# A change to a kernel

A Trainium2 kernel in Tile. Each change is traced through the code before it is run; then its result is given, and at the end why.

## The inputs

From the reference program:

~~~python
kernel_name = 'mk_xattn_ffn_d2_seqx_r4_4a0068'
~~~

The reference program's inputs, by name, type and shape:

~~~text
x: float32 [16, 256, 256]
ctx_1024: float32 [16, 256, 256]
mask_Bx1xSxS2_ik1: int32 [16, 1, 256, 256]
L0_xattn_W_out: float32 [256, 256]
L0_xattn_b_out: float32 [256]
L0_ffn_w1: float32 [1024, 256]
L0_ffn_b1: float32 [1024]
L0_ffn_w2: float32 [256, 1024]
L0_ffn_b2: float32 [256]
L1_xattn_Wq: float32 [256, 256]
L1_xattn_bq: float32 [256]
L1_xattn_Wk: float32 [256, 256]
L1_xattn_bk: float32 [256]
L1_xattn_Wv: float32 [256, 256]
L1_xattn_bv: float32 [256]
L1_xattn_Wo: float32 [256, 256]
L1_xattn_bo: float32 [256]
L1_ffn_Wfc_s: float32 [256, 1024]
L1_ffn_bfc_s: float32 [1024]
L1_ffn_Wproj_s: float32 [1024, 256]
L1_ffn_bproj_s: float32 [256]
L1_ffn_Wr: float32 [256, 8]
L1_ffn_Wfc: float32 [8, 256, 1024]
L1_ffn_bfc: float32 [8, 1024]
L1_ffn_Wproj: float32 [8, 1024, 256]
L1_ffn_bproj: float32 [8, 256]
~~~

## The kernel

This version passes the check below. Parts that the changes do not touch are left out, as marked.

~~~python
from contextlib import ExitStack
import concourse.bass as bass
import concourse.tile as tile
from concourse import bass_isa, mybir
from concourse._compat import with_exitstack
from concourse.masks import make_identity
F32 = mybir.dt.float32
BF16 = mybir.dt.bfloat16
I32 = mybir.dt.int32
U32 = mybir.dt.uint32
AF = mybir.ActivationFunctionType
ALU = mybir.AluOpType
AX = mybir.AxisListType
PSUM = bass.MemoryType.PSUM
DRAM = bass.MemoryType.DRAM
P = 128
LN_EPS = 1e-5
Q_EPS = 1e-8
MAGIC = 12582912.0
MASKED = -(2.0**62) * 1.359375
@with_exitstack
def tile_kernel(ctx: ExitStack, tc: tile.TileContext, io: dict, out: bass.AP):
    nc = tc.nc
    x_d, ctx_d, mask_d = io["x"], io["ctx_1024"], io["mask_Bx1xSxS2_ik1"]
    B, S, D = x_d.shape
    H, HD = 16, 16
    DC = D // P
    QT = S // P
    NT = B * QT
    F = io["L0_ffn_w1"].shape[0]
    FC = F // P
    NE = io["L1_ffn_Wr"].shape[1]
    TB = 4
    NB = NT // TB
    BPB = TB // QT
    TOPK = 6
    scale = 1.0 / float(D) ** 0.5
    big = ctx.enter_context(tc.tile_pool(name="big", bufs=1))
    const = ctx.enter_context(tc.tile_pool(name="const", bufs=1))
    small = ctx.enter_context(tc.tile_pool(name="small", bufs=4))
    until_moe = ctx.enter_context(ExitStack())
    early = until_moe.enter_context(tc.tile_pool(name="early", bufs=1, side="right"))
    kx = until_moe.enter_context(tc.tile_pool(name="kx", bufs=3, side="right"))
    dram = ctx.enter_context(tc.tile_pool(name="dram", bufs=1, space=DRAM))
    x = big.tile([P, NT, D], F32, tag="x", name="x")
    def load_x(b0, b1):
        for b in range(b0, min(b1, B)):
            nc.sync.dma_start(
                x[:, b * QT : (b + 1) * QT, :], x_d[b].rearrange("(t p) d -> p t d", p=P)
            )
    load_x(0, 1)
    ident = const.tile([P, P], F32, name="ident")
    make_identity(nc, ident)
    ones16 = const.tile([P, P], BF16, name="ones16")
    nc.vector.memset(ones16, 1.0)
    ident16 = const.tile([P, P], BF16, name="ident16")
    nc.vector.tensor_copy(ident16, ident)
    ones = const.tile([P, P], F32, name="ones")
    nc.vector.memset(ones, 1.0)
    ST = 256
    MT = (2 * NT * P) // ST + NE - 1
    woutT = early.tile([P, DC, D], F32, name="woutT")
    w1T = early.tile([P, DC, F], BF16, name="w1T")
    w2T = early.tile([P, FC, D], BF16, name="w2T")
    sw1 = early.tile([P, FC], F32, name="sw1")
    def ln_stats(mv, t):
        st = small.tile([P, 6], F32, tag="bn", name=f"bn_{t}")
        nc.vector.bn_stats(st, x[:, t, :])
        nc.vector.bn_aggr(mv[:, t, :], st)
    def ln_rstd(rstd, mv, t0, n, who):
        ve = small.tile([P, n], F32, tag="ve", name=f"ve_{who}_{t0}")
        nc.vector.tensor_scalar(ve, mv[:, t0 : t0 + n, 1], LN_EPS, None, ALU.add)
        sq = small.tile([P, n], F32, tag="sq", name=f"sq_{who}_{t0}")
        nc.scalar.activation(sq, ve, AF.Sqrt)
        r = small.tile([P, n], F32, tag="r0", name=f"r0_{who}_{t0}")
        nc.vector.reciprocal(r, sq)
        u = small.tile([P, n], F32, tag="r1", name=f"r1_{who}_{t0}")
        nc.vector.tensor_mul(u, r, r)
        nc.vector.tensor_mul(u, u, ve)
        nc.vector.tensor_scalar(u, u, -0.5, 1.5, ALU.mult, ALU.add)
        nc.vector.tensor_mul(rstd[:, t0 : t0 + n], r, u)
    def ln_apply(dst, mv, rstd, t):
        nc.vector.tensor_scalar(
            dst, x[:, t, :], mv[:, t, 0:1], rstd[:, t : t + 1], ALU.subtract, ALU.mult
        )
    def new_stats(who):
        mv = const.tile([P, NT, 2], F32, tag="mv_" + who, name="mv_" + who)
        rstd = const.tile([P, NT], F32, tag="rstd_" + who, name="rstd_" + who)
        return mv, rstd
# ... lines 90 to 93 left out
    rmax1 = early.tile([P, NT], F32, name="rmax1")
    wkq = early.tile([P, DC, D], F32, name="wkq")
    wvo = early.tile([P, DC, D], F32, name="wvo")
    bkq = early.tile([P, DC], F32, name="bkq")
    kbq = early.tile([P, DC], F32, name="kbq")
    bvo3 = early.tile([P, D], BF16, name="bvo3")
    csum = early.tile([P, DC, B], F32, name="csum")
    with tc.tile_pool(name="pa", bufs=2) as pa, tc.tile_pool(
        name="ps_w", bufs=3, space=PSUM
    ) as ps_w, tc.tile_pool(name="ps_o", bufs=1, space=PSUM) as ps_o, tc.tile_pool(
        name="ps_m", bufs=1, space=PSUM
    ) as ps_m, tc.manual_schedule(engines={mybir.EngineType.PE}):
        def mtile(shape, name, dtype=F32):
            return ps_m.tile(shape, dtype, tag="m", name=name)
        def columns():
            bt = mtile([P, n_rows], "bt")
            nc.tensor.transpose(bt, brows, ident[:n_rows, :n_rows])
            nc.vector.tensor_copy(bcol, bt)
            yield
        def prep_wout():
            wraw = pa.tile([P, DC, D], F32, tag="wout", bufs=1, name="wout_raw")
            nc.gpsimd.dma_start(wraw, io["L0_xattn_W_out"].rearrange("(c p) d -> p c d", p=P))
            yield
            for ec in range(DC):
                tp = mtile([P, DC, P], f"wo_t{ec}")
                for dc in range(DC):
                    nc.tensor.transpose(tp[:, dc, :], wraw[:, ec, dc * P : (dc + 1) * P], ident)
                nc.scalar.copy(woutT[:, :, ec * P : (ec + 1) * P], tp)
                yield
        def quant_weight(w_d, wT, s, who):
            n_out, n_in = w_d.shape
            oc_n, ic_n = n_out // P, n_in // P
            w = pa.tile([P, oc_n, n_in], F32, tag="wraw", bufs=1, name="w_" + who)
# ... lines 127 to 130 left out
            r = small.tile([P, oc_n], F32, tag="wr" + who, bufs=1, name="r_" + who)
            nc.vector.reciprocal(r, s)
            q = pa.tile([P, oc_n, n_in], BF16, tag="wq", bufs=1, name="q_" + who)
# ... lines 134 to 150 left out
        sw2 = early.tile([P, DC], F32, name="sw2")
        def turned(w, wT, who):
            for ec in range(DC):
                tp = mtile([P, DC, P], f"{who}_t{ec}")
                for c in range(DC):
                    nc.tensor.transpose(tp[:, c, :], w[:, c, ec * P : (ec + 1) * P], ident)
                nc.scalar.copy(wT[:, ec, :], tp.rearrange("p c q -> p (c q)"))
                yield
# ... lines 159 to 184 left out
        def pair_weights():
            wT = [
                pa.tile([P, DC, D], F32, tag="turned", bufs=2, name=f"turned{i}") for i in range(2)
# ... lines 188 to 193 left out
            wvT = pa.tile([P, DC, D], F32, tag="turned", bufs=2, name="turned2")
# ... lines 195 to 197 left out
            for ec in range(DC):
                bvb = pa.tile([P, P], F32, tag="dg", bufs=1, name=f"bvb{ec}")
# ... lines 200 to 203 left out
            left = pa.tile([P, D], F32, tag="bvo", bufs=1, name="bvo")
            nc.vector.tensor_tensor(left, pw, bo_row, ALU.add)
            nc.vector.memset(bvo3, 0.0)
            for i in range(3):
                part = pa.tile([P, D], BF16, tag="bvo_part", bufs=1, name=f"bvo_part{i}")
# ... lines 209 to 213 left out
        def background():
            yield from prep_wout()
            yield from columns()
            yield from quant_weight(io["L0_ffn_w1"], w1T, sw1, "w1")
            yield from quant_weight(io["L0_ffn_w2"], w2T, sw2, "w2")
            yield from pair_weights()
        def stats0(b0, b1):
            t0, t1 = b0 * QT, b1 * QT
            for t in range(t0, t1):
                ln_stats(mv0, t)
            ln_rstd(rstd0, mv0, t0, t1 - t0, "0")
            nc.vector.tensor_scalar(rstd0[:, t0:t1], rstd0[:, t0:t1], scale, None, ALU.mult)
        G = H // 4
        HP = 32
        cxps = [pa.tile([P, QT, H, HP], F32, tag=f"cxp{i}", bufs=1, name=f"cxp{i}") for i in range(4)]
        qps = [pa.tile([P, QT, H, HP], F32, tag=f"qp{i}", bufs=1, name=f"qp{i}") for i in range(2)]
# ... lines 230 to 247 left out
        def clear_slots(j0, j1, after):
            with tc.issue_after(after):
                for j in range(j0, min(j1, MT)):
                    nc.gpsimd.dma_start(
                        xs_d[j * ST : (j + 1) * ST, :].rearrange("(t p) d -> p t d", p=P), zero
                    )
        seqs = {}
        def prep(b):
            cx = pa.tile([P, QT, D], F32, tag="cx", bufs=2, name=f"cx{b}")
            nc.sync.dma_start(cx, ctx_d[b].rearrange("(t p) d -> p t d", p=P))
            mi = pa.tile([P, QT, S], I32, tag="mi", name=f"mi{b}")
# ... lines 259 to 265 left out
            mb = pa.tile([P, QT, S], BF16, tag="mb", bufs=3, name=f"mb{b}")
# ... lines 267 to 278 left out
            kT = pa.tile([P, G, S], F32, tag="kT", bufs=3, name=f"kT{b}")
            qT = pa.tile([P, G, S], F32, tag="qT", name=f"qT{b}")
            mbT = pa.tile([P, QT, S], BF16, tag="mbT", bufs=3, name=f"mbT{b}")
            mx = small.tile([P, QT, H], F32, tag="mx", name=f"mx{b}")
# ... lines 283 to 299 left out
        def largest(b, r):
            pr = seqs[b]
            qt, gp = divmod(r, 2)
            sps = [ps_w.tile([P, 2, 2, S], F32, tag="w", name=f"sp{b}_{r}_{j}") for j in range(2)]
# ... lines 304 to 313 left out
            for j in range(4):
                for g in range(2):
                    h = 4 * (2 * gp + g) + j
                    junk = pa.tile([P, S], BF16, tag="junk", name=f"junk{b}_{r}_{h}")
# ... lines 318 to 327 left out
        def shift(b):
            pr = seqs[b]
            with tc.high_priority():
                nc.vector.tensor_scalar(
                    pr["qp"][:, :, :, HD], pr["mx"], -1.0, None, ALU.mult
                )
            pr["qTa"] = pa.tile([P, G, S], F32, tag="qTa", name=f"qTa{b}")
            turn(pr["qTa"], pr["qp"], 0, f"qTa0_{b}")
            yield
            turn(pr["qTa"], pr["qp"], 2, f"qTa2_{b}")
            yield
        def weights(b, g, pTs):
            pr = seqs[b]
            tps = [ps_w.tile([P, 2, QT, S], F32, tag="w", name=f"st{b}_{g}_{i}") for i in range(2)]
# ... lines 342 to 362 left out
            for i in range(2):
                pT = pa.tile([P, 2, QT, S], F32, tag="pT", bufs=4, name=f"pT{b}_{g}_{i}")
# ... lines 365 to 367 left out
        def values(b, g, pTs):
            pr = seqs[b]
            if g == 0:
                pr["oT"] = pa.tile([P, G, S], F32, tag="oT", name=f"oT{b}")
            if g % 2 == 0:
                pr["o"] = ps_o.tile([P, 2, S], F32, tag="o", name=f"o{b}_{g}")
# ... lines 374 to 385 left out
        def finish(b):
            pr = seqs.pop(b)
            o = pa.tile([P, QT, H, HD], F32, tag="o", name=f"on{b}")
            for t in range(QT):
# ... lines 390 to 396 left out
                ri = small.tile([P, H], F32, tag="ri", name=f"ri{b}_{t}")
# ... lines 398 to 414 left out
            onT = pa.tile([P, DC, QT, P], F32, tag="onT", name=f"onT{b}")
# ... lines 416 to 427 left out
                nc.vector.tensor_tensor(xb, pp, xb, ALU.add)
            for t in range(QT):
                ln_stats(mv1, b * QT + t)
            nc.vector.tensor_reduce(
                rmax1[:, b * QT : (b + 1) * QT], xb, axis=AX.X, op=ALU.max
            )
            yield
        def piece(gen):
            if gen is not None:
                next(gen, None)
        stats0(0, 1)
        first_prep = prep(0)
        piece(first_prep)
        load_x(1, 2)
        stats0(1, 2)
        for _ in first_prep:
            pass
        first_prep = prep(1)
        for r in range(4):
            largest(0, r)
            piece(first_prep)
        piece(first_prep)
        load_x(2, 5)
        vecs = [
            (io["L0_ffn_b1"], FC),
            (io["L0_ffn_b2"], DC),
            (io["L1_xattn_bq"], DC),
            (io["L1_xattn_bk"], DC),
            (io["L1_xattn_bv"], DC),
            (io["L1_ffn_bfc_s"], FC),
        ]
        n_rows = sum(n for _, n in vecs)
        brows = early.tile([n_rows, P], F32, name="brows")
        at, cols = 0, []
        for v_d, n in vecs:
            nc.sync.dma_start(brows[at : at + n, :], v_d.rearrange("(r q) -> r q", q=P))
            cols.append(at)
            at += n
        bcol = const.tile([P, n_rows], F32, name="bcol")
        C_B1, C_B2, C_BQ, C_BK, C_BV, C_BFS = cols
        def row_bcast(name):
            t = early.tile([P, D], F32, name="row_" + name)
            nc.sync.dma_start(t, io[name].partition_broadcast(P))
            return t
        bout_row = row_bcast("L0_xattn_b_out")
        bo_row = row_bcast("L1_xattn_bo")
        def load_w(name, eng):
            t = early.tile([P, DC, D], F32, name="w_" + name)
            eng.dma_start(t, io[name].rearrange("(c p) e -> p c e", p=P))
            return t
        wk = load_w("L1_xattn_Wk", nc.sync)
        wv = load_w("L1_xattn_Wv", nc.sync)
        wq = load_w("L1_xattn_Wq", nc.gpsimd)
        wo = load_w("L1_xattn_Wo", nc.gpsimd)
        wr = early.tile([P, DC, NE], F32, name="wr")
        nc.gpsimd.dma_start(wr, io["L1_ffn_Wr"].rearrange("(c p) e -> p c e", p=P))
        bproj = const.tile([NE + 1, D], F32, name="bproj")
        nc.gpsimd.dma_start(bproj[:NE, :], io["L1_ffn_bproj"])
        nc.gpsimd.dma_start(
            bproj[NE : NE + 1, :], io["L1_ffn_bproj_s"].rearrange("(o d) -> o d", o=1)
        )
        zsel = early.tile([P, 2 * B - 1], F32, name="zsel")
        nc.vector.memset(zsel, 0.0)
        nc.vector.memset(zsel[:, B - 1 : B], 1.0 / D)
        avg = early.tile([B, B], F32, name="avg")
        nc.vector.memset(avg, 1.0 / B)
        iota_l = early.tile([B, S], F32, name="iota_l")
        nc.gpsimd.iota(
            iota_l, pattern=[[1, S]], base=0, channel_multiplier=0, allow_small_or_imprecise_dtypes=True
        )
        iota_j = const.tile([P, MT], F32, name="iota_j")
        nc.gpsimd.iota(
            iota_j, pattern=[[1, MT]], base=0, channel_multiplier=0, allow_small_or_imprecise_dtypes=True
        )
        before = const.tile([P, P], F32, name="before")
        nc.gpsimd.memset(before, 1.0)
        nc.gpsimd.affine_select(
            out=before, in_=before, pattern=[[1, P]], compare_op=ALU.is_gt, fill=0.0, base=0, channel_multiplier=-1
        )
        XW = D + 2
        xs_d = dram.tile([MT * ST, XW], F32, name="xs_d")
        ys_d = dram.tile([2 * (NT * P + ST), D], F32, name="ys_d")
        iota_e = const.tile([P, NE], F32, name="iota_e")
        nc.gpsimd.iota(
            iota_e, pattern=[[1, NE]], base=0, channel_multiplier=0, allow_small_or_imprecise_dtypes=True
        )
        iota_p = const.tile([NE, 1], F32, name="iota_p")
        nc.gpsimd.iota(
            iota_p, pattern=[[0, 1]], base=0, channel_multiplier=1, allow_small_or_imprecise_dtypes=True
        )
        bfc8 = const.tile([NE, F], F32, name="bfc8")
        nc.gpsimd.dma_start(bfc8, io["L1_ffn_bfc"])
        zero = early.tile([P, ST // P, XW], F32, name="zero")
        nc.gpsimd.memset(zero, 0.0)
        nc.gpsimd.iota(
            zero[:, :, 0],
            pattern=[[2 * P, ST // P]],
            base=2 * NT * P,
            channel_multiplier=2,
            allow_small_or_imprecise_dtypes=True,
        )
        rest = background()
        piece(rest)
        stats0(2, 5)
        load_x(5, 9)
        for _ in shift(0):
            pass
        largest(1, 0)
        pend = None
        for b in range(B + 1):
            nxt = prep(b + 2) if b + 2 < B else None
            fin = finish(b - 1) if b > 0 else None
            shf = shift(b + 1) if b + 1 < B else None
            for r in range(4):
                n = 4 * b + r + 5
                jobs = [(nxt, nxt, nxt), (nxt, fin, fin), (nxt, fin, fin), (rest, shf, shf)][r]
                if n < 4 * B:
                    largest(*divmod(n, 4))
                piece(jobs[0])
                if pend is not None:
                    values(*pend)
                piece(jobs[1])
                pend = (b, r, []) if b < B else None
                wts = weights(*pend) if b < B else None
                piece(wts)
                piece(jobs[2])
                piece(wts)
                if r % 2 == 0:
                    piece(rest)
                if r == 0 and b % 4 == 0 and b + 5 < B:
                    stats0(b + 5, min(b + 9, B))
                    load_x(b + 9, b + 13)
        for _ in rest:
            pass
    def all_max(dst, src, who):
        nc.gpsimd.partition_all_reduce(dst, src, P, bass_isa.ReduceOp.max)
    sc = ctx.enter_context(tc.tile_pool(name="sc", bufs=1))
    gp = until_moe.enter_context(tc.tile_pool(name="gp", bufs=1, side="right"))
    cTs = [
        (kx if b < 4 else gp).tile([P, QT * XW], F32, tag=f"cT{b}", bufs=1, name=f"cT{b}")[:, : DC * S].rearrange(
            "p (c s) -> p c s", c=DC
        )
        for b in range(B)
    ]
    EARLY_V = 2
    until_keys = ctx.enter_context(ExitStack())
    gq = until_keys.enter_context(tc.tile_pool(name="gq", bufs=1, side="right"))
    gT = gq.tile([P, B, DC, S], F32, name="gT")
    with tc.tile_pool(name="pb", bufs=2) as pb, tc.tile_pool(
        name="ps_h", bufs=2, space=PSUM
    ) as ps_h, tc.tile_pool(name="ps_b", bufs=2, space=PSUM) as ps_b, tc.tile_pool(
        name="ps_y", bufs=2, space=PSUM
    ) as ps_y:
        ln_rstd(rstd1, mv1, 0, NT, "1")
        g0 = sc.tile([P, NT], F32, name="g0")
        nc.vector.tensor_tensor(g0, rmax1, mv1[:, :, 0], ALU.subtract)
        nc.vector.tensor_mul(g0, g0, rstd1)
        g1 = sc.tile([P, 1], F32, name="g1")
        nc.vector.tensor_reduce(g1, g0, axis=AX.X, op=ALU.max)
        s_in = sc.tile([P, 1], F32, name="s_in")
        all_max(s_in, g1, "in")
        nc.vector.tensor_scalar(s_in, s_in, Q_EPS, 1.0 / 255.0, ALU.max, ALU.mult)
        r_in = sc.tile([P, 1], F32, name="r_in")
        nc.vector.reciprocal(r_in, s_in)
        s1 = sc.tile([P, FC], F32, name="s1")
        nc.vector.tensor_scalar(s1, sw1, s_in, None, ALU.mult)
        bq1 = sc.tile([P, FC], F32, name="bq1")
        nc.vector.reciprocal(bq1, s1)
        nc.vector.tensor_mul(bq1, bq1, bcol[:, C_B1 : C_B1 + FC])
        nc.vector.tensor_scalar(bq1, bq1, MAGIC, MAGIC, ALU.add, ALU.subtract)
        nc.vector.tensor_mul(bq1, bq1, s1)
        rq = sc.tile([P, NT], F32, name="rq")
        nc.vector.tensor_scalar(rq, rstd1, r_in, None, ALU.mult)
        qT = pb.tile([P, DC, NT * P], BF16, tag="qT", bufs=1, name="qT")
        hmax = sc.tile([P, FC, NB], F32, name="hmax")
        def first(blk, ph, fc):
            for c in range(DC):
                nc.tensor.matmul(
                    ph,
                    w1T[:, c, fc * P : (fc + 1) * P],
                    qT[:, c, blk * 512 : (blk + 1) * 512],
                    start=(c == 0),
                    stop=(c == DC - 1),
                )
        def keys1(b):
            cx = kx.tile([P, QT, D], F32, tag="cx", name=f"ck{b}")
            nc.sync.dma_start(cx, ctx_d[b].rearrange("(t p) d -> p t d", p=P))
            tp = ps_b.tile([P, DC, QT, P], F32, tag="b", name=f"ctp{b}")
            for c in range(DC):
                for t in range(QT):
                    nc.tensor.transpose(tp[:, c, t, :], cx[:, t, c * P : (c + 1) * P], ident)
            cT = cTs[b]
            for c in range(DC):
                nc.scalar.activation(
                    cT[:, c, ::-1],
                    tp[:, c].rearrange("p t q -> p (t q)"),
                    AF.Copy,
                    accum_out=csum[:, c, b : b + 1],
                )
            pk = ps_b.tile([P, DC, S], F32, tag="b", name=f"pk{b}")
            for oc in range(DC):
                for ic in range(DC):
                    nc.tensor.matmul(
                        pk[:, oc, :],
                        wkq[:, ic, oc * P : (oc + 1) * P],
                        cT[:, ic, :],
                        start=(ic == 0),
                        stop=(ic == DC - 1),
                    )
            for oc in range(DC):
                nc.scalar.activation(
                    gT[:, b, oc, ::-1], pk[:, oc, :], AF.Identity, bias=bkq[:, oc : oc + 1]
                )
        def values1(b, pool, tag):
            pv = pool.tile([P, QT, D], F32, tag=tag, name=f"pv{b}")
            for t in range(QT):
                nc.tensor.matmul(pv[:, t, :], ones16[:65, :], bvo3[:65, :], start=True, stop=False)
                for c in range(DC):
                    nc.tensor.matmul(
                        pv[:, t, :],
                        cTs[b][:, c, t * P : (t + 1) * P],
                        wvo[:, c, :],
                        start=False,
                        stop=(c == DC - 1),
                    )
            nc.scalar.copy(cTs[b], pv)
        keyed = iter(range(B))
        for _ in range(2):
            keys1(next(keyed))
        for b in range(EARLY_V):
            values1(b, ps_b, "b")
        for blk in range(NB):
            qi = pb.tile([P, TB, D], BF16, tag="qi", name=f"qi{blk}")
            for i in range(TB):
                t = blk * TB + i
                u = pb.tile([P, D], F32, tag="u", bufs=4, name=f"u{t}")
                ln_apply(u, mv1, rq, t)
                nc.vector.tensor_scalar(u, u, MAGIC, MAGIC, ALU.add, ALU.max)
                nc.vector.tensor_scalar(qi[:, i, :], u, MAGIC, 255.0, ALU.subtract, ALU.min)
            for c in range(DC):
                tp = ps_b.tile([P, TB, P], BF16, tag="b", name=f"qtp{blk}_{c}")
                for i in range(TB):
                    nc.tensor.transpose(tp[:, i, :], qi[:, i, c * P : (c + 1) * P], ident16)
                nc.scalar.copy(
                    qT[:, c, blk * 512 : (blk + 1) * 512], tp.rearrange("p i q -> p (i q)")
                )
            for f0 in range(0, FC, 2):
                ph = ps_h.tile([P, 2, 512], F32, tag="h", name=f"ph1_{blk}_{f0}")
                for f in range(2):
                    first(blk, ph[:, f, :], f0 + f)
                nc.vector.tensor_reduce(
                    hmax[:, f0 : f0 + 2, blk], ph, axis=AX.X, op=ALU.max
                )
                if f0 == 2 or (f0 == 6 and blk % 2 == 0):
                    keys1(next(keyed))
        for b in keyed:
            keys1(b)
        m1 = sc.tile([P, FC], F32, name="m1")
        nc.vector.tensor_reduce(m1, hmax, axis=AX.X, op=ALU.max)
        nc.vector.tensor_mul(m1, m1, s1)
        nc.vector.tensor_tensor(m1, m1, bq1, ALU.add)
        m2 = sc.tile([P, 1], F32, name="m2")
        nc.vector.tensor_reduce(m2, m1, axis=AX.X, op=ALU.max)
        s_h = sc.tile([P, 1], F32, name="s_h")
        all_max(s_h, m2, "h")
        nc.vector.tensor_scalar(s_h, s_h, Q_EPS, 1.0 / 255.0, ALU.max, ALU.mult)
        r_h = sc.tile([P, 1], F32, name="r_h")
        nc.vector.reciprocal(r_h, s_h)
        a1 = sc.tile([P, FC], F32, name="a1")
        nc.vector.tensor_scalar(a1, s1, r_h, None, ALU.mult)
        c1 = sc.tile([P, FC], F32, name="c1")
        nc.vector.tensor_scalar(c1, bq1, r_h, None, ALU.mult)
        s2 = sc.tile([P, DC], F32, name="s2")
        nc.vector.tensor_scalar(s2, sw2, s_h, None, ALU.mult)
        bq2 = sc.tile([P, DC], F32, name="bq2")
        nc.vector.reciprocal(bq2, s2)
        nc.vector.tensor_mul(bq2, bq2, bcol[:, C_B2 : C_B2 + DC])
        nc.vector.tensor_scalar(bq2, bq2, MAGIC, MAGIC, ALU.add, ALU.subtract)
        nc.vector.tensor_mul(bq2, bq2, s2)
        def hidden(blk, hq, f0):
            ph = ps_h.tile([P, 2, 512], F32, tag="h", name=f"ph2_{blk}_{f0}")
            for f in range(2):
                fc = f0 + f
                first(blk, ph[:, f, :], fc)
                h32 = pb.tile([P, 512], F32, tag="h32", bufs=4, name=f"h32_{blk}_{fc}")
                nc.scalar.activation(
                    h32,
                    ph[:, f, :],
                    AF.Relu,
                    bias=c1[:, fc : fc + 1],
                    scale=a1[:, fc : fc + 1],
                )
                nc.vector.tensor_scalar(hq[:, fc, :], h32, MAGIC, MAGIC, ALU.add, ALU.subtract)
        def second(blk, hq):
            yT = pb.tile([P, DC, 512], F32, tag="yT", name=f"yT{blk}")
            for c in range(DC):
                py = ps_y.tile([P, 512], F32, tag="y", name=f"py{blk}_{c}")
                for fc in range(FC):
                    nc.tensor.matmul(
                        py,
                        w2T[:, fc, c * P : (c + 1) * P],
                        hq[:, fc, :],
                        start=(fc == 0),
                        stop=(fc == FC - 1),
                    )
                nc.scalar.activation(
                    yT[:, c, :], py, AF.Identity, bias=bq2[:, c : c + 1], scale=s2[:, c : c + 1]
                )
                yield
            for i0 in range(0, TB, 2):
                t = blk * TB + i0
                tp = ps_b.tile([P, 2, D], F32, tag="b", name=f"ytp{blk}_{i0}")
                for i in range(2):
                    for c in range(DC):
                        nc.tensor.transpose(
                            tp[:, i, c * P : (c + 1) * P],
                            yT[:, c, (i0 + i) * P : (i0 + i + 1) * P],
                            ident,
                        )
                nc.vector.tensor_tensor(x[:, t : t + 2, :], tp, x[:, t : t + 2, :], ALU.add)
                for i in range(2):
                    ln_stats(mv2, t + i)
                if i0 + 2 == TB:
                    ln_rstd(rstd2, mv2, blk * TB, TB, "2")
                yield
        pend = None
        for blk in range(NB + 1):
            hq = pb.tile([P, FC, 512], BF16, tag="hq", name=f"hq{blk}") if blk < NB else None
            for f0 in range(0, FC, 2):
                if blk < NB:
                    hidden(blk, hq, f0)
                if pend is not None:
                    next(pend, None)
            pend = second(blk, hq) if blk < NB else None
    sw = ctx.enter_context(tc.tile_pool(name="sw", bufs=1))
    def load_expert(e):
        fc_d = io["L1_ffn_Wfc_s"] if e < 0 else io["L1_ffn_Wfc"][e]
        pj_d = io["L1_ffn_Wproj_s"] if e < 0 else io["L1_ffn_Wproj"][e]
        wf = sw.tile([P, DC, F], F32, tag="wf", name=f"wf{e}")
        nc.sync.dma_start(wf, fc_d.rearrange("(c p) f -> p c f", p=P))
        wp = sw.tile([P, FC, D], F32, tag="wp", name=f"wp{e}")
        nc.sync.dma_start(wp, pj_d.rearrange("(c p) d -> p c d", p=P))
        return wf, wp
    shared_w = load_expert(-1)
    W = S + P
    md = dram.tile([B, P, W], F32, name="md")
    banks = ctx.enter_context(ExitStack())
    ps_c = banks.enter_context(tc.tile_pool(name="ps_c", bufs=3, space=PSUM))
    ps_d = banks.enter_context(tc.tile_pool(name="ps_d", bufs=2, space=PSUM))
    ps_r = banks.enter_context(tc.tile_pool(name="ps_r", bufs=1, space=PSUM))
    pr = ps_r.tile([B, S], F32, tag="r", name="pr")
    with tc.tile_pool(name="pc", bufs=2) as pc:
        def diagonals(b, skew):
            nc.tensor.matmul(
                pr, zsel[:, B - 1 - b : 2 * B - 1 - b], skew, start=(b == 0), stop=(b == B - 1)
            )
        queue = []
        for blk in range(NB):
            xn = pc.tile([P, TB, D], F32, tag="xn", name=f"xn2_{blk}")
            for i in range(TB):
                ln_apply(xn[:, i, :], mv2, rstd2, blk * TB + i)
            q = pc.tile([P, DC, BPB, W], F32, tag="q", name=f"q{blk}")
            for c in range(DC):
                tp = ps_c.tile([P, BPB, QT, P], F32, tag="c", name=f"x2tp{blk}_{c}")
                for i in range(TB):
                    nc.tensor.transpose(
                        tp[:, i // QT, i % QT, :], xn[:, i, c * P : (c + 1) * P], ident
                    )
                nc.vector.tensor_copy(
                    q[:, c, :, :S], tp.rearrange("p b t q -> p b (t q)")
                )
                nc.scalar.copy(q[:, c, :, S:], tp[:, :, 0, :])
            for i in range(BPB):
                b = blk * BPB + i
                pm = ps_d.tile([P, S], F32, tag="d", name=f"pm{b}")
                n = 0
                for j in range(QT):
                    for c in range(DC):
                        nc.tensor.matmul(
                            pm,
                            gT[:, b, c, j * P : (j + 1) * P],
                            q[:, c, i, j * P : j * P + S],
                            start=(n == 0),
                            stop=(n == QT * DC - 1),
                        )
                        n += 1
                m = pc.tile([P, W], F32, tag="m", bufs=3, name=f"m{b}")
                nc.vector.tensor_copy(m[:, :S], pm)
                nc.scalar.copy(m[:, S:], pm[:, :P])
                nc.sync.dma_start(md[b], m)
                skew = pc.tile([P, S], F32, tag="skew", bufs=5, name=f"skew{b}")
                src = md[b]
                nc.sync.dma_start(skew, bass.AP(src.tensor, src.offset, [[W + 1, P], [1, S]]))
                queue.append((b, skew))
            while len(queue) > 3:
                diagonals(*queue.pop(0))
        for args in queue:
            diagonals(*args)
        for b in range(EARLY_V, B):
            values1(b, ps_c, "c")
    until_keys.close()
    with tc.tile_pool(name="pt", bufs=1) as pc:
        r = pc.tile([B, S], F32, tag="r", bufs=1, name="r")
        pk = ps_d.tile([B, 1], F32, tag="d", name="pconst")
        bkb = pc.tile([P, DC, B], F32, name="bkb")
        for c in range(DC):
            nc.vector.tensor_scalar(
                bkb[:, c, :],
                bcol[:, C_BK + c : C_BK + c + 1].to_broadcast([P, B]),
                float(S),
                None,
                ALU.mult,
            )
        for c in range(DC):
            nc.tensor.matmul(
                pk, csum[:, c, :], kbq[:, c : c + 1], start=(c == 0), stop=False
            )
        for c in range(DC):
            nc.tensor.matmul(
                pk,
                bkb[:, c, :],
                bcol[:, C_BQ + c : C_BQ + c + 1],
                start=False,
                stop=(c == DC - 1),
            )
        kconst = pc.tile([B, 1], F32, name="kconst")
        nc.vector.tensor_scalar(kconst, pk, 1.0 / D, None, ALU.mult)
        nc.vector.tensor_scalar(r, pr, kconst, None, ALU.add)
        pm = ps_r.tile([B, S], F32, tag="r", name="pmean")
        nc.tensor.matmul(pm, avg, r, start=True, stop=True)
        mean = pc.tile([B, S], F32, tag="mean", bufs=1, name="mean")
        nc.vector.tensor_copy(mean, pm)
        top = pc.tile([B, 8], F32, tag="top", bufs=1, name="top")
        nc.vector.max(top, mean)
        idx = pc.tile([B, 8], U32, tag="idx", bufs=1, name="idx")
        nc.vector.max_index(idx, top, mean)
        idf = pc.tile([B, 8], F32, tag="idf", bufs=1, name="idf")
        nc.vector.tensor_copy(idf, idx)
        sel = pc.tile([B, S], F32, tag="sel", bufs=1, name="sel")
        nc.vector.tensor_scalar(sel, iota_l, idf[:, 0:1], None, ALU.is_equal)
        for k in range(1, TOPK):
            nc.vector.scalar_tensor_tensor(
                sel, iota_l, idf[:, k : k + 1], sel, ALU.is_equal, ALU.add
            )
        off = pc.tile([B, S], F32, tag="off", bufs=1, name="off")
        nc.vector.tensor_scalar(off, sel, -1.0, 3.0e38, ALU.add, ALU.mult)
        z = pc.tile([B, S], F32, tag="z", bufs=1, name="z")
        nc.vector.tensor_tensor(z, r, off, ALU.add)
        zm = pc.tile([B, 1], F32, tag="zm", bufs=1, name="zm")
        nc.vector.tensor_reduce(zm, z, axis=AX.X, op=ALU.max)
        nc.vector.tensor_scalar(z, z, zm, -1.0e4, ALU.subtract, ALU.max)
        nc.scalar.activation(z, z, AF.Exp)
        zs = pc.tile([B, 1], F32, tag="zs", bufs=1, name="zs")
        nc.vector.tensor_reduce(zs, z, axis=AX.X, op=ALU.add)
        nc.vector.reciprocal(zs, zs)
        cw = pc.tile([B, 2, S], F32, tag="cw", bufs=1, name="cw")
        for i in range(2):
            nc.vector.tensor_scalar(cw[:, i, ::-1], z, zs, None, ALU.mult)
        cd = dram.tile([B, 2 * S], F32, name="cd")
        nc.sync.dma_start(cd, cw.rearrange("b i s -> b (i s)"))
    late = ctx.enter_context(tc.tile_pool(name="late", bufs=1))
    with tc.tile_pool(name="pe", bufs=2) as pc:
        xnT = late.tile([P, DC, NT * P], F32, name="xnT")
        xn3 = []
        plg = ps_r.tile([P, NT, NE], F32, tag="lg", name="plg")
        def delays(b):
            cm = pc.tile([P, QT, S], F32, tag="cm", bufs=3, name=f"cm{b}")
            src = cd[b]
            nc.sync.dma_start(
                cm, bass.AP(src.tensor, src.offset, [[1, P], [P, QT], [1, S]])
            )
            po = ps_d.tile([P, QT, D], F32, tag="d", name=f"po{b}")
            for i in range(QT):
                for t in range(QT):
                    nc.tensor.matmul(
                        po[:, i, :],
                        cm[:, t, i * P : (i + 1) * P],
                        cTs[b][:, t, :],
                        start=(t == 0),
                        stop=(t == QT - 1),
                    )
            xb = x[:, b * QT : (b + 1) * QT, :]
            nc.vector.tensor_tensor(xb, po, xb, ALU.add)
            for t in range(QT):
                ln_stats(mv3, b * QT + t)
        def norm3(blk):
            ln_rstd(rstd3, mv3, blk * TB, TB, "3")
            xn = []
            for b in range(blk * BPB, (blk + 1) * BPB):
                rows = (kx if b < 4 else gp).tile(
                    [P, QT, XW], F32, tag=f"cT{b}", bufs=1, name=f"xn3_{b}"
                )
                nc.gpsimd.iota(
                    rows[:, :, 0],
                    pattern=[[2 * P, QT]],
                    base=2 * P * QT * b,
                    channel_multiplier=2,
                    allow_small_or_imprecise_dtypes=True,
                )
                xn3.append(rows)
                xn += [rows[:, t, 1 : 1 + D] for t in range(QT)]
            for i in range(TB):
                ln_apply(xn[i], mv3, rstd3, blk * TB + i)
            for c in range(DC):
                tp = ps_c.tile([P, TB, P], F32, tag="c", name=f"x3tp{blk}_{c}")
                for i in range(TB):
                    nc.tensor.transpose(tp[:, i, :], xn[i][:, c * P : (c + 1) * P], ident)
                nc.any.tensor_copy(
                    xnT[:, c, blk * 512 : (blk + 1) * 512], tp.rearrange("p i q -> p (i q)")
                )
            for i in range(TB):
                t = blk * TB + i
                for c in range(DC):
                    nc.tensor.matmul(
                        plg[:, t, :],
                        xnT[:, c, t * P : (t + 1) * P],
                        wr[:, c, :],
                        start=(c == 0),
                        stop=(c == DC - 1),
                    )
        for blk in range(NB):
            for i in range(BPB):
                delays(blk * BPB + i)
            if blk > 0:
                norm3(blk - 1)
        norm3(NB - 1)
        lg = sc.tile([P, NT, NE], F32, name="lg")
        nc.vector.tensor_copy(lg, plg)
    banks.close()
    ps_f = ctx.enter_context(tc.tile_pool(name="ps_f", bufs=4, space=PSUM))
    ps_p = ctx.enter_context(tc.tile_pool(name="ps_p", bufs=2, space=PSUM))
    ps_g = ctx.enter_context(tc.tile_pool(name="ps_g", bufs=2, space=PSUM))
    md_ = ctx.enter_context(tc.tile_pool(name="md_", bufs=1))
    gate = md_.tile([P, NT, NE + 1], F32, name="gate")
    l8 = md_.tile([P, NT, 8], F32, name="l8")
    i8 = md_.tile([P, NT, 8], U32, name="i8")
    for t in range(NT):
        nc.vector.max(l8[:, t, :], lg[:, t, :])
        nc.vector.max_index(i8[:, t, :], l8[:, t, :], lg[:, t, :])
    if8 = md_.tile([P, NT, 2], F32, name="if8")
    nc.vector.tensor_copy(if8, i8[:, :, 0:2])
    iob = iota_e.unsqueeze(1).to_broadcast([P, NT, NE])
    hot = [md_.tile([P, NT, NE], F32, name=f"hot{k}") for k in range(2)]
    for k in range(2):
        nc.vector.tensor_tensor(
            hot[k], iob, if8[:, :, k : k + 1].to_broadcast([P, NT, NE]), ALU.is_equal
        )
    both = md_.tile([P, NT, NE], F32, name="both")
    nc.vector.tensor_tensor(both, hot[0], hot[1], ALU.add)
    cur, step = both, 1
    while step < NT:
        nxt = md_.tile([P, NT, NE], F32, tag="scan", bufs=2, name=f"scan{step}")
        nc.vector.tensor_copy(nxt[:, :step, :], cur[:, :step, :])
        nc.vector.tensor_tensor(nxt[:, step:, :], cur[:, step:, :], cur[:, : NT - step, :], ALU.add)
        cur, step = nxt, 2 * step
    rank = md_.tile([P, NT, NE], F32, name="rank")
    nc.vector.tensor_tensor(rank, cur, both, ALU.subtract)
    pq = ps_g.tile([P, 2, NE], F32, tag="g", name="pcount")
    nc.tensor.matmul(pq[:, 0, :], before, cur[:, NT - 1, :], start=True, stop=True)
    nc.tensor.matmul(pq[:, 1, :], ones, cur[:, NT - 1, :], start=True, stop=True)
    cnt = md_.tile([P, 2, NE], F32, name="cnt")
    nc.vector.tensor_copy(cnt, pq)
    nt_e = md_.tile([P, NE], F32, name="nt_e")
    nc.vector.tensor_scalar(nt_e, cnt[:, 1, :], 1.0 / ST, (ST - 1) / 2 / ST, ALU.mult, ALU.add)
    nc.vector.tensor_scalar(nt_e, nt_e, MAGIC, MAGIC, ALU.add, ALU.subtract)
    first_t = md_.tile([P, NE], F32, name="first_t")
    nc.vector.memset(first_t[:, 0:1], 0.0)
    for e in range(1, NE):
        nc.vector.tensor_tensor(
            first_t[:, e : e + 1], first_t[:, e - 1 : e], nt_e[:, e - 1 : e], ALU.add
        )
    off = md_.tile([P, NE], F32, name="off")
    nc.vector.scalar_tensor_tensor(off, first_t, float(ST), cnt[:, 0, :], ALU.mult, ALU.add)
    nc.vector.tensor_tensor(rank, rank, off.unsqueeze(1).to_broadcast([P, NT, NE]), ALU.add)
    slot = md_.tile([P, 2, NT], F32, name="slot")
    pick = md_.tile([P, NT, NE], F32, name="pick")
# ... lines 1004 to 1006 left out
    slot_i = md_.tile([P, 2, NT], U32, name="slot_i")
    nc.vector.tensor_copy(slot_i, slot)
    ge = md_.tile([P, MT, NE], F32, name="ge")
# ... lines 1010 to 1015 left out
    ej = md_.tile([P, MT], F32, name="ej")
    nc.vector.tensor_reduce(ej, ge, axis=AX.X, op=ALU.add)
    nc.vector.tensor_scalar(ej, ej, -1.0, None, ALU.add)
    ei = md_.tile([1, MT], I32, name="ei")
    nc.vector.tensor_copy(ei, ej[0:1, :])
    ed = md_.tile([P, NT], F32, name="ed")
    nc.vector.tensor_tensor(ed, l8[:, :, 1], l8[:, :, 0], ALU.subtract)
    nc.scalar.activation(ed, ed, AF.Exp)
    gw = md_.tile([P, NT, 2], F32, name="gw")
# ... lines 1025 to 1035 left out
    def scatter(t, after):
        if t % QT == 0:
            nc.vector.tensor_copy(xn3[t // QT][:, :, 1 + D], if8[:, t : t + QT, 0])
        for k in range(2):
# ... lines 1040 to 1047 left out
            tc.add_manual_dep(
                ins,
                after.name,
                mybir.DependencyInfo(mybir.DependencyClass.Sync, mybir.DependencyReason.DATA),
                reason="a batch with each unit",
            )
            scatters.append(ins)
    oneT = md_.tile([NE, MT], F32, name="oneT")
    nc.vector.tensor_scalar(oneT, ej[:NE, :], iota_p, None, ALU.is_equal)
    pq = ps_g.tile([P, FC, MT], F32, tag="g", name="pbias")
# ... lines 1058 to 1061 left out
    bsel = md_.tile([P, MT, FC], F32, name="bsel")
    nc.vector.tensor_copy(bsel.rearrange("p j f -> p f j"), pq)
    with tc.tile_pool(name="pd", bufs=2) as pd:
        first_acts = []
        def hidden_part(wf, rhs, bias, name):
            hT = pd.tile([P, FC, ST], F32, tag="hT", bufs=3, name="hT" + name)
            acts = []
            for fc in range(FC):
                ph = ps_f.tile([P, ST], F32, tag="f", name=f"pf{name}_{fc}")
# ... lines 1071 to 1086 left out
        NU = NT * P // ST
        U0 = 11
        gateTs = {}
        def shared_fc(u):
            return hidden_part(
                shared_w[0],
                xnT[:, :, u * ST : (u + 1) * ST],
                bcol[:, C_BFS : C_BFS + FC],
                f"s{u}",
            )
        def gates_turned(u, pool, bufs=2):
            t0 = 2 * u
            tp = ps_g.tile([NE + 1, 2, P], F32, tag="g", name=f"gtp{u}")
            for i in range(2):
                nc.tensor.transpose(tp[:, i, :], gate[:, t0 + i, :], ident)
            gateT = pool.tile([NE + 1, 2, P], F32, tag="gateT", bufs=bufs, name=f"gateT{u}")
            nc.vector.tensor_copy(gateT, tp)
            return gateT
        def shared_proj(u, hT):
# ... lines 1106 to 1108 left out
            po = ps_p.tile([P, 2, D], F32, tag="p", name=f"pps{u}")
# ... lines 1110 to 1120 left out
        def routed_fc(j):
            e = nc.sync.value_load(ei[0:1, j : j + 1], min_val=0, max_val=NE - 1)
            wf = mw.tile([P, DC, F], F32, tag="wf", name=f"wf{j}")
# ... lines 1124 to 1127 left out
            wp = mw.tile([P, FC, D], F32, tag="wp", name=f"wp{j}")
# ... lines 1129 to 1132 left out
            xj = pe.tile([P, 2, XW], F32, tag="xj", bufs=3, name=f"xj{j}")
# ... lines 1134 to 1136 left out
            for other in scatters:
                tc.add_manual_dep(
                    ins,
                    other.name,
                    mybir.DependencyInfo(mybir.DependencyClass.Sync, mybir.DependencyReason.DATA),
                    reason="any scatter may fill this tile",
                )
            tp = ps_g.tile([P, DC, 2, P], F32, tag="g", name=f"xjtp{j}")
# ... lines 1145 to 1147 left out
            xjT = pe.tile([P, DC, ST], F32, tag="xjT", name=f"xjT{j}")
            nc.vector.tensor_copy(xjT, tp.rearrange("p c t q -> p c (t q)"))
            to = pe.tile([P, 2], U32, tag="to", bufs=3, name=f"to{j}")
# ... lines 1151 to 1154 left out
        def routed_proj(j, wp, to, hT):
            po = ps_p.tile([P, 2, D], F32, tag="p", name=f"ppr{j}")
# ... lines 1157 to 1165 left out
            yj = pe.tile([P, 2, D], F32, tag="yj", name=f"yj{j}")
# ... lines 1167 to 1183 left out
        shared_proj(*pend)
        until_moe.close()
        mw = ctx.enter_context(tc.tile_pool(name="mw", bufs=2, side="right"))
        pe = ctx.enter_context(tc.tile_pool(name="pe_", bufs=2, side="right"))
# ... lines 1188 to 1196 left out
        def combine(u):
            t0 = 2 * u
            yg = pe.tile([P, 2, 2 * D], F32, tag="yg", bufs=5, name=f"yg{u}")
# ... lines 1200 to 1215 left out
        def leave(u):
            b, q0 = divmod(2 * u, QT)
            nc.sync.dma_start(
                out[b].rearrange("(t p) d -> p t d", p=P)[:, q0 : q0 + 2, :],
                x[:, 2 * u : 2 * u + 2, :],
            )
# ... lines 1222 to 1236 left out
_INS = [
# ... lines 1238 to 1245 left out
_OUTS = [((16, 256, 256), "float32")]
def kernel(**inputs):
    import numpy as _np
    import concourse.bacc as _bacc
    import concourse.tile as _tile
    from concourse import mybir as _mybir
    from concourse.bass_utils import run_bass_kernel_spmd as _run
    nc = _bacc.Bacc("TRN2", target_bir_lowering=False, num_devices=1)
    arrays, io = {}, {}
    for name in _INS:
        a = _np.ascontiguousarray(inputs[name])
        arrays[f"in_{name}_dram"] = a
        io[name] = nc.dram_tensor(
# ... lines 1259 to 1261 left out
    for i, (shape, dtype) in enumerate(_OUTS):
        dt = _mybir.dt.from_np(_np.dtype(dtype))
        outs.append(nc.dram_tensor(f"out_{i}_dram", shape, dt, kind="ExternalOutput").ap())
# ... lines 1265 to 1270 left out
~~~

## The check

Each version is built for the chip and then run in the instruction-level simulator with its race detector on. The run must end, and the outputs must be finite and agree with the reference within bounds. A version can fail by a data race, a semaphore race, a deadlock, NaN or inf, wrong values, a read of memory that it has not written, or a refusal by the build. The simulator fills memory that was never written with NaN and refuses most reads of bytes that still belong to an earlier tile. Tile gives a tile its slot at its first write; tiles of one tag take their slots in the order in which the code first writes them, while other ready work may be reordered; a deadlock over slots is found when the kernel is built.

## Change 1, to the kernel above

~~~diff
--- before.py
+++ after.py
@@ -569,7 +569,6 @@
         )
         for b in range(B)
     ]
-    EARLY_V = 2
     until_keys = ctx.enter_context(ExitStack())
     gq = until_keys.enter_context(tc.tile_pool(name="gq", bufs=1, side="right"))
     gT = gq.tile([P, B, DC, S], F32, name="gT")
@@ -652,10 +651,11 @@
                     )
             nc.scalar.copy(cTs[b], pv)
         keyed = iter(range(B))
-        for _ in range(2):
+        for _ in range(4):
             keys1(next(keyed))
-        for b in range(EARLY_V):
-            values1(b, ps_b, "b")
+        valued = iter(range(B))
+        for _ in range(4):
+            values1(next(valued), ps_b, "b")
         for blk in range(NB):
             qi = pb.tile([P, TB, D], BF16, tag="qi", name=f"qi{blk}")
             for i in range(TB):
@@ -678,7 +678,7 @@
                 nc.vector.tensor_reduce(
                     hmax[:, f0 : f0 + 2, blk], ph, axis=AX.X, op=ALU.max
                 )
-                if f0 == 2 or (f0 == 6 and blk % 2 == 0):
+                if f0 == 2 or (f0 == 6 and blk % 4 == 0):
                     keys1(next(keyed))
         for b in keyed:
             keys1(b)
@@ -782,6 +782,8 @@
                 pr, zsel[:, B - 1 - b : 2 * B - 1 - b], skew, start=(b == 0), stop=(b == B - 1)
             )
         queue = []
+        for _ in range(3):
+            values1(next(valued), ps_c, "c")
         for blk in range(NB):
             xn = pc.tile([P, TB, D], F32, tag="xn", name=f"xn2_{blk}")
             for i in range(TB):
@@ -821,10 +823,12 @@
                 queue.append((b, skew))
             while len(queue) > 3:
                 diagonals(*queue.pop(0))
+        ordered = ExitStack()
+        ordered.enter_context(tc.manual_schedule(engines={mybir.EngineType.PE}))
+        for _ in range(2):
+            values1(next(valued), ps_c, "c")
         for args in queue:
             diagonals(*args)
-        for b in range(EARLY_V, B):
-            values1(b, ps_c, "c")
     until_keys.close()
     with tc.tile_pool(name="pt", bufs=1) as pc:
         r = pc.tile([B, S], F32, tag="r", bufs=1, name="r")
@@ -855,6 +859,9 @@
         nc.vector.tensor_scalar(r, pr, kconst, None, ALU.add)
         pm = ps_r.tile([B, S], F32, tag="r", name="pmean")
         nc.tensor.matmul(pm, avg, r, start=True, stop=True)
+        for b in valued:
+            values1(b, ps_c, "c")
+        ordered.close()
         mean = pc.tile([B, S], F32, tag="mean", bufs=1, name="mean")
         nc.vector.tensor_copy(mean, pm)
         top = pc.tile([B, 8], F32, tag="top", bufs=1, name="top")
~~~

### Trace

**Step 1. The hunks.**
- Hunk 1 deletes `EARLY_V`.
- Hunk 2 makes four `keys1` calls instead of two before the block loop, creates `valued = iter(range(B))`, and runs four `values1` on pool `ps_b`, tag "b".
- Hunk 3 changes `blk % 2` to `blk % 4` in the condition for an extra `keys1`.
- Hunk 4 runs three `values1` on `ps_c`, tag "c", before the xn2 loop.
- Hunk 5 enters `manual_schedule` for PE through an `ExitStack`, runs two `values1`, then the remaining diagonals. The old loop over `range(EARLY_V, B)` goes.
- Hunk 6 runs the rest of `valued` on `ps_c` after the `pmean` matmul, inside pool "pt", then closes `ordered`.

**Step 2. Names.** Is `EARLY_V` still read? Its two printed uses were `for b in range(EARLY_V)` and `range(EARLY_V, B)`, and both are replaced. `valued` is created in the same function scope before its first `next`. `values1` is a function-scope name, and its `pv` is local. `for b in valued` rebinds the outer `b`; the later `delays(b)`, `norm3` and list comprehensions bind their own. `pm`, which `mean` reads afterwards, is not rebound by `values1`. The names hold.

**Step 3. Counting keys.** The output shape (16, 256, 256) gives B=16, S=D=256, so QT=2, DC=2, NT=32, NB=8, BPB=2. Four keys go first (b=0..3). With FC=8, blk 0 takes two (f0=2 and f0=6), giving b=4,5. Blks 1 to 3 take one each, b=6,7,8. Blk 4 takes two, b=9,10. Blks 5 to 7 take b=11,12,13. `for b in keyed` takes 14 and 15. That is 4+8+2=14 from `next` and 2 from the tail, so no `StopIteration`. A smaller FC only lowers the `next` count. Every b is keyed exactly once, so all of `gT` and `csum` is written.

**Step 4. Counting values.** 4 (b=0..3) + 3 (4,5,6) + 2 (7,8) + 7 (9..15) = 16. Each runs once. This matters because `nc.scalar.copy(cTs[b], pv)` overwrites its own source: a second run would corrupt it, and a missing one would leave the context in place of values. Neither occurs.

**Step 5. Does any values1 precede its keys1?** `values1(0..3)` follow `keys1(0..3)` in the code. Those read `cT[:, ic, :]` for `pk` before the copy overwrites it, so the overwrite is a tracked write after read. By the time of hunk 4 all sixteen keys are traced. `gT` and `csum` are separate tiles that the overwrite does not touch. Thus `pm` matmuls with `gT[:, b, ...]` and the `pconst` matmuls with `csum[:, c, :]` keep their data.

**Step 6. Last consumer.** `delays(b)` reads `cTs[b][:, t, :]` as values. The final seven overwrites stand in pool "pt", before "pe" opens, so `delays(9..15)` come later in the code and Tile adds the read-after-write wait. `norm3` takes the next tile of tag `cT{b}` only after that: `norm3(0)` follows `delays(0..3)`, and the last follows `delays(15)`. No old handle is used after its slot moves on.

**Step 7. Life of what values1 reads after `until_keys.close()`.** That close frees `gq`, which holds only `gT`. `values1` reads `ones16` (const), `bvo3` and `wvo` (early), and `cTs` (`kx` or `gp`). Those last pools hang on `until_moe`, closed only after `shared_proj(*pend)`. `ps_c` hangs on `banks`, closed after "pe". Everything is alive. Lines of `pair_weights` that fill `wvo` are left out, but they run in the first phase, as `for _ in rest` drains them before any value.

**Step 8. PSUM size and bits.** `pv` is [P, 2, 256] F32, 2048 bytes, one bank. `ps_c` 3 + `ps_d` 2 + `ps_r` tags "r" and "lg" 2 makes 7 of 8 banks, unchanged. Inside a `pv`, group t=1 starts with `start=True` in the same bank as t=0; the Trainium skill's PSUM page says this clears the bank's bits, not data. Group t=0 has already had its last matmul, so nothing is lost. Does a `values1` start disturb the open accumulation in `pr`? The `pr` tile has its own bank in `ps_r`, and the zero region is confined to the bank written. The diagonals for 0..15 continue correctly across the new matmuls.

**Step 9. Slots in `ps_b`.** With two slots, order is ctp0, pk0, ..., ctp3, pk3, pv0..pv3, then qtp tiles. Each is freed by a scalar copy or activation depending only on its own matmuls and on work earlier in the code. PE is not manually ordered there, so slot turnover needs nothing later.

**Step 10. Manual PE order and a cycle.** The fixed order is pv7, pv8, remaining diagonals, pconst, pmean, pv9..pv15.
- pv7 needs a "c" slot, freed by copies of x2tp tiles or pv4..6, all earlier.
- The queue at the end: after blk 7 it is cut to three, b=13,14,15. Their skew tiles need DMAs through `md`, which depend on `pm` matmuls traced earlier than the manual part.
- pconst needs a `ps_d` slot, freed by `m` copies, and `bkb`, whose bytes may overlap pool `pc`. Releasing those needs the diagonals, which stand ahead on PE.
- pmean needs the single "r" slot. `pr` is released by `nc.vector.tensor_scalar(r, pr, kconst, ...)`, needing the diagonals and `kconst` from pconst, both ahead.
- pv9 needs a slot freed by the copies of pv4..pv8; pv12 by pv9's copy. No copy waits on `mean`.

All edges point backwards in code order, so there is no cycle.

**Step 11. The context that overlaps pools.** `ordered` opens inside pool "pc" and closes inside "pt", so pools close and open while PE is manual. Does anything force nesting? The pools themselves still close in stack order: "pc", then the right-side `gq`, then "pt" opens. `ordered` is its own stack holding only a scheduling mode. The Trainium skill does not say whether the builder objects; the printed code shows no dependence of a pool on it. This stays a residual doubt rather than a fault.

**Step 12. Operand rules and engines.** No new instruction form appears. The copies from PSUM are by ScalarE with F32 into SBUF, legal under the PSUM page's access table. Scalar neighbours of the new copies touch other tiles, and Tile's waits cover same-bank access by PE and ScalarE. No tile is added, so SBUF space is untouched.

**Step 13. Weighing.** Counts, order, lifetimes and slots all close. The riskiest access is the in-place overwrite of `cTs[9..15]` in "pt". It is closed by `for b in valued:` standing before the `delays` calls and by `kx`/`gp` living until `until_moe.close()`. The remaining risk is the interleaved `manual_schedule` scope. The forecast is that the version passes.

Verdict before the run: it passes the check (chance of passing: 87 in 100).

### Result

The version passed the check. It also gave the right result on a Trainium2 chip.

## Why change 1 passed

A near version read memory that it had not written, or went out of bounds:

~~~text
RuntimeError: Attempt to read data for sbuf tensor cT2_5547 (id: 1010) accessed memory that's uninitialized
~~~

From that version to this one:

~~~diff
--- before.py
+++ after.py
@@ -652,5 +652,5 @@
             nc.scalar.copy(cTs[b], pv)
         keyed = iter(range(B))
-        for _ in range(2):
+        for _ in range(4):
             keys1(next(keyed))
         valued = iter(range(B))
@@ -679,5 +679,5 @@
                     hmax[:, f0 : f0 + 2, blk], ph, axis=AX.X, op=ALU.max
                 )
-                if f0 == 2 or (f0 == 6 and blk % 2 == 0):
+                if f0 == 2 or (f0 == 6 and blk % 4 == 0):
                     keys1(next(keyed))
         for b in keyed:
~~~

The easiest place to break was the early batch of `values1`. Each call reads `cTs[b][:, c, t * P : (t + 1) * P]` and copies the result back over `cTs[b]`. Only `keys1(b)` fills that tile beforehand, through its `nc.scalar.activation` into `cT[:, c, ::-1]`.

Four values run before the block loop, and `for _ in range(4): keys1(next(keyed))` gives them b=0..3. The near version kept `range(2)`, so only `cTs[0]` and `cTs[1]` were filled. The third call, `values1(2)`, then read tile `cT2` ahead of any writer in program order, and the message names `cT2_5547` as uninitialized. Tile orders accesses as traced and cannot wait for a later writer. That rule comes from the code together with the message.

The `blk % 4` condition is not what cures the read. It spreads the remaining keys: 4 before the loop, 8 at `f0 == 2`, 2 at `f0 == 6`, and 2 in the tail make 16. With `blk % 2` the count would be 4+8+4=16 with an empty tail, still in range (not run).

The later values follow all sixteen keys and precede `delays`.

The trace in hindsight. Step 5 decided it, with the counts of steps 3 and 4: keys 0..3 precede values 0..3, and every tile is overwritten once, after `pk` has read it.

Step 10 is false in "pv9 needs a slot freed by the copies of pv4..pv8". Tag "c" has three slots, and the three tiles before pv9 are `x2tp7_1`, pv7 and pv8, so the oldest is `x2tp7_1`, released by its `tensor_copy` and `scalar.copy`. pv4..pv6 were recycled in the xn2 loop. That dependence also points backwards, so the absence of a cycle stands.

The result settles step 11's doubt about a `manual_schedule` opened in "pc" and closed in "pt". Step 7 leans on left-out lines of `pair_weights` for `wvo`.

To carry over. When calls that consume and overwrite a tile are moved earlier or increased in number, count the producer calls traced before them and check that each consumed index is already written, then recount both iterators to the end.
